# A complete raw-Bass kernel for the adaLN block: modulation, filter setup, a pipelined first norm and projection, a three-part bf16 Toeplitz long convolution, and a merged MLP and two-expert FFN pipeline

A Trainium2 kernel in raw Bass, reviewed for correctness before it was run.

## The reference

~~~python
import numpy as np
import jax
import jax.numpy as jnp
def _softmax(x, axis=-1):
    return jax.nn.softmax(x, axis=axis)
def _gelu(x):
    return jax.nn.gelu(x, approximate=True)
def _silu(x):
    return jax.nn.silu(x)
def _sigmoid(x):
    return jax.nn.sigmoid(x)
def _layernorm(x, axis=-1, eps=1e-05):
    m = jnp.mean(x, axis=axis, keepdims=True)
    v = jnp.var(x, axis=axis, keepdims=True)
    return (x - m) / jnp.sqrt(v + eps)
def _scatter_add(tgt, idx, src, axis=0):
    return tgt.at[idx].add(src)
def _segment_sum(src, seg, n):
    return jax.ops.segment_sum(src, seg, n)
kernel_name = 'mk_adaln_d1_jaxref_r8_5b7c06'
def setup_inputs(seed: int=0):
    np.random.seed(seed)
    _w = jnp.asarray
    def _L0_attn_setup():
        import jax, jax.numpy as jnp
        import numpy as np
        B, L, D, S, K, FF = (2, 512, 128, 16, 3, 336)
        EPS = 1e-06
        def rmsnorm(x, w):
            var = jnp.mean(x * x, axis=-1, keepdims=True)
            return x * jax.lax.rsqrt(var + EPS) * w
        key = jax.random.key(seed)
        ks = jax.random.split(key, 12)
        return {'u': jax.random.normal(ks[0], (B, L, D), jnp.float32), 'pre_norm_w': jnp.ones((D,), jnp.float32), 'in_proj_w': jax.random.normal(ks[1], (3 * D, D), jnp.float32) * D ** (-0.5), 'short_w': jax.random.normal(ks[2], (3 * D, 1, K), jnp.float32) * 0.3, 'short_b': jax.random.normal(ks[3], (3 * D,), jnp.float32) * 0.02, 'log_poles': -(jax.random.uniform(ks[4], (D, S, 1), jnp.float32) * 0.3 + 0.001), 'residues': jax.random.normal(ks[5], (D, S), jnp.float32) * S ** (-0.5), 'D_skip': jax.random.normal(ks[6], (D,), jnp.float32) * 0.02, 'out_proj_w': jax.random.normal(ks[7], (D, D), jnp.float32) * D ** (-0.5), 'post_norm_w': jnp.ones((D,), jnp.float32), 'l1_w': jax.random.normal(ks[8], (FF, D), jnp.float32) * D ** (-0.5), 'l2_w': jax.random.normal(ks[9], (FF, D), jnp.float32) * D ** (-0.5), 'l3_w': jax.random.normal(ks[10], (D, FF), jnp.float32) * FF ** (-0.5)}
    _L0_attn_in = _L0_attn_setup()
    def _L0_ffn_setup():
        import jax, jax.numpy as jnp
        import numpy as np
        D_MODEL = 128
        HIDDEN = 512
        N_ROUTING = 2
        key = jax.random.key(seed)
        ks = jax.random.split(key, 10)
        s = 0.02
        x = jax.random.normal(ks[0], (4, 512, D_MODEL), dtype=jnp.float32)
        gate_w = jax.random.normal(ks[1], (N_ROUTING, D_MODEL), dtype=jnp.float32) * s
        w1 = jax.random.normal(ks[2], (N_ROUTING, D_MODEL, HIDDEN), dtype=jnp.float32) * s
        b1 = jax.random.normal(ks[3], (N_ROUTING, HIDDEN), dtype=jnp.float32) * s
        w2 = jax.random.normal(ks[4], (N_ROUTING, HIDDEN, D_MODEL), dtype=jnp.float32) * s
        b2 = jax.random.normal(ks[5], (N_ROUTING, D_MODEL), dtype=jnp.float32) * s
        sw1 = jax.random.normal(ks[6], (D_MODEL, HIDDEN), dtype=jnp.float32) * s
        sb1 = jax.random.normal(ks[7], (HIDDEN,), dtype=jnp.float32) * s
        sw2 = jax.random.normal(ks[8], (HIDDEN, D_MODEL), dtype=jnp.float32) * s
        sb2 = jax.random.normal(ks[9], (D_MODEL,), dtype=jnp.float32) * s
        return {'x': x, 'gate_w': gate_w, 'w1': w1, 'b1': b1, 'w2': w2, 'b2': b2, 'sw1': sw1, 'sb1': sb1, 'sw2': sw2, 'sb2': sb2}
    _L0_ffn_in = _L0_ffn_setup()
    _L0_c = _w((lambda *s: np.random.randn(*s).astype(np.float32) * 0.05)(32, 128))
    _L0_wmod = _w((lambda *s: np.random.randn(*s).astype(np.float32) * 0.05)(128, 6 * 128) * 128 ** (-0.5))
    _d = {'L0_attn_u': _L0_attn_in['u'], 'L0_attn_pre_norm_w': _L0_attn_in['pre_norm_w'], 'L0_attn_in_proj_w': _L0_attn_in['in_proj_w'], 'L0_attn_short_w': _L0_attn_in['short_w'], 'L0_attn_short_b': _L0_attn_in['short_b'], 'L0_attn_log_poles': _L0_attn_in['log_poles'], 'L0_attn_residues': _L0_attn_in['residues'], 'L0_attn_D_skip': _L0_attn_in['D_skip'], 'L0_attn_out_proj_w': _L0_attn_in['out_proj_w'], 'L0_attn_post_norm_w': _L0_attn_in['post_norm_w'], 'L0_attn_l1_w': _L0_attn_in['l1_w'], 'L0_attn_l2_w': _L0_attn_in['l2_w'], 'L0_attn_l3_w': _L0_attn_in['l3_w'], 'L0_ffn_gate_w': _L0_ffn_in['gate_w'], 'L0_ffn_w1': _L0_ffn_in['w1'], 'L0_ffn_b1': _L0_ffn_in['b1'], 'L0_ffn_w2': _L0_ffn_in['w2'], 'L0_ffn_b2': _L0_ffn_in['b2'], 'L0_ffn_sw1': _L0_ffn_in['sw1'], 'L0_ffn_sb1': _L0_ffn_in['sb1'], 'L0_ffn_sw2': _L0_ffn_in['sw2'], 'L0_ffn_sb2': _L0_ffn_in['sb2'], 'L0_c': _L0_c, 'L0_wmod': _L0_wmod}
    _x0 = _d['L0_attn_u']
    _d['L0_attn_u'] = jax.random.normal(jax.random.fold_in(jax.random.key(seed), 1), (32, 256, 128), dtype=_x0.dtype)
    del _x0
    return _d
def reference(L0_attn_u, L0_attn_pre_norm_w, L0_attn_in_proj_w, L0_attn_short_w, L0_attn_short_b, L0_attn_log_poles, L0_attn_residues, L0_attn_D_skip, L0_attn_out_proj_w, L0_attn_post_norm_w, L0_attn_l1_w, L0_attn_l2_w, L0_attn_l3_w, L0_ffn_gate_w, L0_ffn_w1, L0_ffn_b1, L0_ffn_w2, L0_ffn_b2, L0_ffn_sw1, L0_ffn_sb1, L0_ffn_sw2, L0_ffn_sb2, L0_c, L0_wmod):
    def _L0_attn_ref(u, pre_norm_w, in_proj_w, short_w, short_b, log_poles, residues, D_skip, out_proj_w, post_norm_w, l1_w, l2_w, l3_w):
        import jax, jax.numpy as jnp
        import numpy as np
        B, L, D, S, K, FF = (2, 512, 128, 16, 3, 336)
        EPS = 1e-06
        def rmsnorm(x, w):
            var = jnp.mean(x * x, axis=-1, keepdims=True)
            return x * jax.lax.rsqrt(var + EPS) * w
        Lc = u.shape[1]
        z = rmsnorm(u, pre_norm_w) @ in_proj_w.T
        zc = z.transpose(0, 2, 1)
        z_pre = jax.lax.conv_general_dilated(zc, short_w, window_strides=(1,), padding=[(K - 1, 0)], dimension_numbers=('NCH', 'OIH', 'NCH'), feature_group_count=3 * D)
        z_pre = z_pre + short_b[None, :, None]
        x2, x1, v = jnp.split(z_pre, 3, axis=1)
        t = jnp.arange(Lc, dtype=jnp.float32)
        h = jnp.sum(residues[:, :, None] * jnp.exp(log_poles * t[None, None, :]), axis=1)
        xv = x1 * v
        n = 2 * Lc
        Xf = jnp.fft.rfft(xv, n=n)
        Hf = jnp.fft.rfft(h, n=n)
        yconv = jnp.fft.irfft(Xf * Hf[None], n=n)[..., :Lc]
        y = (yconv + xv * D_skip[None, :, None]) * x2
        y = y.transpose(0, 2, 1)
        y = y @ out_proj_w.T + u
        zm = rmsnorm(y, post_norm_w)
        mlp = jax.nn.gelu(zm @ l1_w.T) * (zm @ l2_w.T) @ l3_w.T
        return y + mlp
    def _L0_ffn_ref(x, gate_w, w1, b1, w2, b2, sw1, sb1, sw2, sb2):
        import jax, jax.numpy as jnp
        import numpy as np
        D_MODEL = 128
        HIDDEN = 512
        N_ROUTING = 2
        B, S, D = x.shape
        xf = x.reshape(-1, D)
        gate_scores = xf @ gate_w.T
        gate_probs = jax.nn.softmax(gate_scores, axis=-1)
        top1 = jnp.argmax(gate_probs, axis=-1)
        one_hot = jax.nn.one_hot(top1, N_ROUTING, dtype=xf.dtype)
        masked = xf[None, :, :] * one_hot.T[:, :, None]
        h = jax.nn.relu(jnp.einsum('end,edh->enh', masked, w1) + b1[:, None, :])
        expert_out = jnp.einsum('enh,ehd->end', h, w2) + b2[:, None, :]
        routing_output = expert_out.sum(axis=0)
        shared = jax.nn.relu(xf @ sw1 + sb1) @ sw2 + sb2
        return (routing_output + shared).reshape(B, S, D)
    x = L0_attn_u
    mod = (_silu(L0_c) @ L0_wmod).reshape(L0_c.shape[0], 6, 1, -1)
    sa, ca, ga, sb, cb, gb = (mod[:, 0], mod[:, 1], mod[:, 2], mod[:, 3], mod[:, 4], mod[:, 5])
    ga = (2 * (ga >= 0) - 1) * jnp.maximum(jnp.abs(ga), 0.25)
    gb = (2 * (gb >= 0) - 1) * jnp.maximum(jnp.abs(gb), 0.25)
    h = _layernorm(x, axis=-1) * (1 + ca) + sa
    x = x + ga * _L0_attn_ref(h, L0_attn_pre_norm_w, L0_attn_in_proj_w, L0_attn_short_w, L0_attn_short_b, L0_attn_log_poles, L0_attn_residues, L0_attn_D_skip, L0_attn_out_proj_w, L0_attn_post_norm_w, L0_attn_l1_w, L0_attn_l2_w, L0_attn_l3_w)
    h = _layernorm(x, axis=-1) * (1 + cb) + sb
    x = x + gb * _L0_ffn_ref(h, L0_ffn_gate_w, L0_ffn_w1, L0_ffn_b1, L0_ffn_w2, L0_ffn_b2, L0_ffn_sw1, L0_ffn_sb1, L0_ffn_sw2, L0_ffn_sb2)
    return x
_drawn_inputs = setup_inputs
def setup_inputs(seed=0):
    import zlib
    import numpy as np
    out = dict(_drawn_inputs(seed))
    spreads = {'L0_attn_pre_norm_w': (1.0, 0.2), 'L0_attn_post_norm_w': (1.0, 0.2)}
    factors = {'L0_attn_short_b': 6.381,
     'L0_attn_D_skip': 30.778,
     'L0_ffn_gate_w': 4.705,
     'L0_ffn_w1': 4.013,
     'L0_ffn_b1': 8.0,
     'L0_ffn_w2': 3.286,
     'L0_ffn_b2': 7.859,
     'L0_ffn_sw1': 4.058,
     'L0_ffn_sb1': 8.0,
     'L0_ffn_sw2': 3.283,
     'L0_ffn_sb2': 8.0}
    for name, (base, spread) in spreads.items():
        noise = np.random.default_rng([zlib.crc32(name.encode()), seed]).standard_normal(out[name].shape)
        drawn = base * np.exp(spread * noise) if base else spread * noise
        out[name] = jnp.asarray(drawn.astype(out[name].dtype))
    for name, factor in factors.items():
        out[name] = (out[name] * factor).astype(out[name].dtype)
    return out
~~~

## The kernel

A first version; none has passed the check yet.

The whole block runs on one core with hand-placed semaphores, and `res` and `x2T` stay in SBUF. Phase 1 normalises, projects and applies the short convolution in a software pipeline with lags 0 to 3. Phase 2 does the 256-tap convolution as Toeplitz matmuls on operands split into three bf16 parts. Phase 3 overlaps the mixer tail of group `s` with the FFN of group `s-1`, and large buffers are reused between phases to fit SBUF.

~~~python
from contextlib import ExitStack
import concourse.bass as bass
from concourse import mybir
F32 = mybir.dt.float32
BF16 = mybir.dt.bfloat16
ALU = mybir.AluOpType
ACT = mybir.ActivationFunctionType
ds = bass.ds
P = 128
LN_EPS = 1e-5
RMS_EPS = 1e-6
TILES = 4
GT = TILES * P
def pack_columns(widths):
    at, out = 0, {}
    for name, w in widths:
        out[name] = (at, at + w)
        at += w
    return out, at
def setup_columns(batch, poles, length):
    return pack_columns([("cT", batch), ("wmod", 6 * P), ("residues", poles), ("log_poles", poles), ("d_skip", 1),
                         ("short_w", 9), ("short_b", 3), ("pre_w", 1), ("post_w", 1), ("gate", 2),
                         ("ident", P), ("time", length)])
def weight_columns(ff, hidden):
    return pack_columns([("out", P), ("l1", ff), ("l2", ff), ("up", 3 * hidden), ("down", 3 * hidden), ("up_b", 3 * hidden // P)])
def adaln_block(nc, x, setup, win, weights, l3w, b2, out, batch, length, poles, ff, hidden):
    TOK = batch * length
    NG = TOK // GT
    NT = TOK // P
    SEQ = GT // length
    FFC = 3
    FW = ff // FFC
    UP = 3 * hidden // P
    CG = 8
    NCG = P // CG
    PARTS = 3
    REG = PARTS * CG * NT
    HW = 3 * P
    SLOTS = 4
    assert length == 2 * P and ff % FFC == 0 and FW <= P and NCG % SLOTS == 0
    sc, setup_w = setup_columns(batch, poles, length)
    wc, weights_w = weight_columns(ff, hidden)
    MOD = 7
    with ExitStack() as ctx:
        def sb(name, shape, dt=F32):
            return ctx.enter_context(nc.sbuf_tensor(name, shape, dt))
        def sem(name):
            return ctx.enter_context(nc.semaphore(name))
        bank = [ctx.enter_context(nc.psum_tensor(f"bank{i}", [P, 512], F32)) for i in range(8)]
        filt_dram = nc.dram_tensor("filter_parts", [P, PARTS * HW], BF16)
        mod_dram = nc.dram_tensor("modulation", [batch, MOD * P], F32)
        cst = sb("cst", [P, setup_w])
        win_sb = sb("win_sb", [P, 3 * P])
        w_sb = sb("w_sb", [P, weights_w])
        l3_sb = sb("l3_sb", [FW, FFC * P])
        gate_sb = sb("gate_sb", [P, P])
        res = sb("res", [P, TOK])
        x2T = sb("x2T", [P, TOK])
        xv = sb("xv", [P, NCG * REG], BF16)
        y_all = xv[:, :].bitcast(F32)
        toep_w = CG * PARTS * 2 * P
        big = sb("big", [P, SLOTS * toep_w // 2])
        toep = big[:, :].bitcast(BF16)
        def C(name):
            return cst[:, sc[name][0]:sc[name][1]]
        def W(name):
            return w_sb[:, wc[name][0]:wc[name][1]]
        ident = C("ident")
        silu_c = sb("silu_c", [P, batch])
        small = sb("small", [P, 64])
        mod1 = sb("mod1", [P, SEQ * 2 * P])
        stats1 = sb("stats1", [P, TILES * 6])
        mv1 = sb("mv1", [P, TILES * 2])
        rstd1 = sb("rstd1", [P, TILES])
        cent = sb("cent", [P, GT])
        sumsq1 = sb("sumsq1", [P, TILES])
        rms1 = sb("rms1", [P, TILES])
        half = sb("half", [P, TILES])
        hnorm = sb("hnorm", [P, GT])
        hT = sb("hT", [P, GT])
        acc1 = sb("acc1", [P, GT])
        accv = sb("accv", [P, GT])
        xvT = sb("xvT", [P, GT])
        rest = sb("rest", [P, GT])
        junk = sb("junk", [P, GT], BF16)
        decay = [y_all[:, i * length:(i + 1) * length] for i in range(4)]
        filt = y_all[:, 4 * length:5 * length]
        filt_r = [y_all[:, (5 + i) * length:(6 + i) * length] for i in range(2)]
        filt_p = xv[:, 14 * length:14 * length + PARTS * HW]
        mod_at = 8 * length * 2
        mod_sb = y_all[0:batch, mod_at:mod_at + MOD * P]
        bias2 = y_all[0:batch, mod_at + MOD * P:mod_at + (MOD + 3) * P]
        sign = y_all[0:batch, mod_at + (MOD + 3) * P:mod_at + (MOD + 5) * P]
        at = [0]
        def part(width, rows=P):
            at[0] += width
            return big[0:rows, at[0] - width:at[0]]
        hid = part(UP * GT)
        mlp = part(FFC * GT, FW)
        yx, y2, znorm, zT = part(GT), part(GT), part(GT), part(GT)
        yc = hnorm
        hn2, h2T, h2T1, h2T0 = acc1, accv, xvT, hT
        xin = rest[:, :]
        xin3 = xin.rearrange("p (t c) -> p t c", c=P)
        ffo2 = sb("ffo2", [P, GT])[:, :]
        mod3 = sb("mod3", [P, SEQ * 4 * P])
        modg = mod1[:, 0:SEQ * P]
        names = """setup_in win_in w_in x_in0 x_in1 mod_out filt_out silu mod_mm mod_ps mod_a mod_b mod_c mod_ready bias2_in half_set
        decay_done filt_acc filt_d filt_1 filt_2 filt_3 filt_4 filt_5 filt_ready win_scaled w_scaled gate_set
        mod1_in bn1 mvar1 veps1 rstd1_s cent_s h_s sumsq1_s meps1 rms1_s hnorm_s trh hT_s z_s acc_s tap1 conv_s
        xvT_s trx xv1_s rest_s xv2_s xv3_s
        conv_mm y_act y_dve
        yc_s trY yx_s up_mm up_act up_dve outp y2_s sumsq2 meps2 rms2 znorm_s trZ zT_s gelu_s mlp_s l3_mm a_s ag_s xn_s
        bn2 mvar2 veps2 rstd2_s cent2 h2_s trH h2T_s router x1_s x0_s down_mm ffo_s addb fin xin_in mod3_in modg_in stored""".split()
        S = {n: sem(n) for n in names}
        toep_in = [sem(f"toep_in{i}") for i in range(SLOTS)]
        passed = {str(e.engine): sem(f"passed{i}") for i, e in enumerate((nc.scalar, nc.vector, nc.gpsimd))}
        block = ctx.enter_context(nc.Block())
        x_tok = x.rearrange("(t p) c -> p t c", p=P)
        out_tok = out.rearrange("(t p) c -> p t c", p=P)
        res3 = res[:, :].rearrange("p (t c) -> p t c", c=P)
        def hold(engine, name, value):
            engine.wait_ge(S[name], value)
            engine.sem_inc(passed[str(engine.engine)], 1)
        def tok(s, j):
            return res[:, ds(s * GT + j * P, P)]
        def group(s):
            return res[:, ds(s * GT, GT)]
        def by_channel(ap):
            return ap.rearrange("p (j g c) -> p g c j", j=TILES, c=CG)
        def packed(ap):
            return ap.rearrange("p (g c j) -> p g c j", j=TILES, c=CG)
        def xv_part(n, s):
            v = xv[:, :].rearrange("p (g q) -> p g q", q=REG)[:, :, n * CG * NT:(n + 1) * CG * NT]
            return v.rearrange("p g (c t) -> p g c t", t=NT)[:, :, :, ds(s * TILES, TILES)]
        def y_group(s):
            v = y_all.rearrange("p (g q) -> p g q", q=REG // 2)[:, :, 0:CG * NT]
            return v.rearrange("p g (c t) -> p g c t", t=NT)[:, :, :, ds(s * TILES, TILES)]
        def mod_rows(first, count, s):
            v = mod_dram.ap()[ds(s * SEQ, SEQ), first * P:(first + count) * P]
            return bass.AP(tensor=v.tensor, offset=v.offset, ap=[[0, P]] + [list(d) for d in v.ap])
        def mod_tile(t, row, rows, b):
            at = (b * rows + row) * P
            return t[:, at:at + P]
        P1_LAG = 3
        def phase1(engine, step):
            for s in range(P1_LAG):
                step(s)
            with engine.Fori(P1_LAG, NG) as s:
                step(s, True)
            for s in range(NG, NG + P1_LAG):
                step(s)
        def has(s, g_lag, loop):
            return loop or 0 <= s - g_lag < NG
        def phase3(engine, step):
            step(0, True, False)
            with engine.Fori(1, NG) as s:
                step(s, True, True)
            step(NG, False, True)
        KS = UP + 2 * FFC
        UB = bank[4:8]
        def up_filled(s, k):
            return s * KS - UP + k + 1
        def up_emptied(s, k):
            return s * (KS // 2) - UP // 2 + k // 2 + 1
        @block.sync
        def _(sp):
            sp.dma_start(cst[:, :], setup).then_inc(S["setup_in"], 16)
            sp.dma_start(res3[:, 0:P1_LAG * TILES, :], x_tok[:, 0:P1_LAG * TILES, :]).then_inc(S["x_in0"], 16)
            b2_all = bass.AP(tensor=b2.tensor, offset=0, ap=[[0, batch], [1, 3 * P]])
            sp.dma_start(bias2, b2_all).then_inc(S["bias2_in"], 16)
            sp.dma_start(win_sb[:, :], win).then_inc(S["win_in"], 16)
            sp.dma_start(res3[:, P1_LAG * TILES:, :], x_tok[:, P1_LAG * TILES:, :]).then_inc(S["x_in1"], 16)
            sp.dma_start(w_sb[:, :], weights).then_inc(S["w_in"], 16)
            sp.dma_start(l3_sb[:, :], l3w).then_inc(S["w_in"], 16)
            sp.wait_ge(S["mod_ready"], 1)
            sp.dma_start(mod_dram.ap(), mod_sb).then_inc(S["mod_out"], 16)
            sp.wait_ge(S["mod_out"], 16)
            sp.dma_start(mod1[:, :], mod_rows(0, 2, 0)).then_inc(S["mod1_in"], 16)
            sp.wait_ge(S["filt_ready"], 1)
            sp.dma_start(filt_dram.ap(), filt_p).then_inc(S["filt_out"], 16)
            sp.wait_ge(S["filt_out"], 16)
            def load_toeplitz(cg, slot):
                src = filt_dram.ap()[ds(cg * CG, CG), 0:1]
                rows = bass.AP(tensor=src.tensor, offset=src.offset, ap=[[1, P], [HW, CG * PARTS], [1, 2 * P]])
                dst = toep[:, slot * toep_w:(slot + 1) * toep_w].rearrange("p (r k) -> p r k", k=2 * P)
                sp.dma_start(dst, rows).then_inc(toep_in[slot], 16)
            for slot in range(SLOTS):
                load_toeplitz(slot, slot)
            def load_mod1(s):
                sp.wait_ge(S["h_s"], s)
                sp.dma_start(mod1[:, :], mod_rows(0, 2, s)).then_inc(S["mod1_in"], 16)
            with sp.Fori(1, NG) as s:
                load_mod1(s)
            with sp.Fori(1, NCG // SLOTS) as r:
                for slot in range(SLOTS):
                    sp.wait_ge(S["conv_mm"], (r - 1) * SLOTS + slot + 1)
                    load_toeplitz(r * SLOTS + slot, slot)
            sp.wait_ge(S["xv3_s"], NG)
            sp.dma_start(xin3, x_tok[:, 0:TILES, :]).then_inc(S["xin_in"], 16)
            sp.dma_start(mod3[:, :], mod_rows(2, 4, 0)).then_inc(S["mod3_in"], 16)
            def step(s, mixer, ffn, last=False):
                if mixer and not last:
                    sp.wait_ge(S["xn_s"], s + 1)
                    sp.dma_start(xin3, x_tok[:, ds((s + 1) * TILES, TILES), :]).then_inc(S["xin_in"], 16)
                    sp.wait_ge(S["addb"], s + 1)
                    sp.dma_start(mod3[:, :], mod_rows(2, 4, s + 1)).then_inc(S["mod3_in"], 16)
                if ffn:
                    sp.wait_ge(S["fin"], s)
                    sp.dma_start(out_tok[:, ds((s - 1) * TILES, TILES), :], res3[:, ds((s - 1) * TILES, TILES), :]).then_inc(S["stored"], 16)
                if mixer:
                    if ffn:
                        sp.wait_ge(S["ffo_s"], s)
                    sp.dma_start(modg, mod_rows(6, 1, s)).then_inc(S["modg_in"], 16)
            step(0, True, False)
            with sp.Fori(1, NG - 1) as s:
                step(s, True, True)
            step(NG - 1, True, True, last=True)
            step(NG, False, True)
            sp.wait_ge(S["stored"], 16 * NG)
        @block.scalar
        def _(act):
            act.wait_ge(S["setup_in"], 16)
            act.activation(silu_c[:, :], C("cT"), ACT.Silu).then_inc(S["silu"], 1)
            for n in range(poles):
                if n >= 4:
                    act.wait_ge(S["filt_acc"], n - 3)
                lp = C("log_poles")[:, n:n + 1]
                act.activation(decay[n % 4], C("time"), ACT.Exp, scale=lp).then_inc(S["decay_done"], 1)
            def step(s, loop=False):
                if has(s, 1, loop):
                    hold(act, "h_s", s)
                    for j in range(TILES):
                        i = act.activation(junk[:, j * P:(j + 1) * P], tok(s - 1, j), ACT.Square, accum_out=sumsq1[:, j:j + 1])
                    i.then_inc(S["sumsq1_s"], 1)
                if has(s, 2, loop):
                    for n, (k, dst) in enumerate(((1, acc1[:, :]), (2, accv[:, :]), (0, x2T[:, ds((s - 2) * GT, GT)]))):
                        hold(act, "z_s", (s - 2) * 3 + n + 1)
                        if n < 2 and has(s, 3, loop):
                            hold(act, "xvT_s", s - 2)
                        act.activation(dst, bank[1 + n][:, :], ACT.Identity, scale=C("short_w")[:, 3 * k + 2:3 * k + 3],
                                       bias=C("short_b")[:, k:k + 1]).then_inc(S["acc_s"], 1)
                if has(s, 1, loop):
                    hold(act, "rms1_s", s)
                    if has(s, 2, loop):
                        hold(act, "trh", s - 1)
                    for j in range(TILES):
                        i = act.activation(hnorm[:, j * P:(j + 1) * P], tok(s - 1, j), ACT.Copy, scale=rms1[:, j:j + 1])
                    i.then_inc(S["hnorm_s"], 1)
                    act.wait_ge(S["trh"], s)
                    if has(s, 2, loop):
                        act.wait_ge(S["z_s"], (s - 1) * 3)
                    act.activation(hT[:, :], bank[0][:, :], ACT.Copy).then_inc(S["hT_s"], 1)
                if has(s, 3, loop):
                    hold(act, "trx", s - 2)
                    act.activation(xv_part(0, s - 3), by_channel(bank[4][:, :]), ACT.Copy).then_inc(S["xv1_s"], 1)
            phase1(act, step)
            def put(cg, b):
                hold(act, "conv_mm", cg + 1)
                act.activation(y_all[:, ds(cg * (REG // 2), CG * NT)], bank[4 + b][:, :], ACT.Copy).then_inc(S["y_act"], 1)
            with act.Fori(0, NCG // SLOTS) as r:
                for b in range(0, SLOTS, 2):
                    put(r * SLOTS + b, b)
            def relu(s, k):
                act.wait_ge(S["up_mm"], up_filled(s, k))
                act.activation(hid[:, k * GT:(k + 1) * GT], UB[k % 4][:, :], ACT.Relu,
                               bias=W("up_b")[:, k:k + 1]).then_inc(S["up_act"], 1)
            def step3(s, mixer, ffn):
                if ffn:
                    for k in (0, 2, 4):
                        relu(s, k)
                if mixer:
                    act.wait_ge(S["y2_s"], s + 1)
                    for j in range(TILES):
                        i = act.activation(junk[:, j * P:(j + 1) * P], y2[:, j * P:(j + 1) * P], ACT.Square, accum_out=sumsq1[:, j:j + 1])
                    i.then_inc(S["sumsq2"], 1)
                if ffn:
                    relu(s, 6)
                if mixer:
                    act.wait_ge(S["rms2"], s + 1)
                    for j in range(TILES):
                        i = act.activation(znorm[:, j * P:(j + 1) * P], y2[:, j * P:(j + 1) * P], ACT.Copy, scale=rms1[:, j:j + 1])
                    i.then_inc(S["znorm_s"], 1)
                if ffn:
                    relu(s, 8)
                if mixer:
                    act.wait_ge(S["trZ"], s + 1)
                    act.activation(zT, bank[1][:, :], ACT.Copy).then_inc(S["zT_s"], 1)
                if ffn:
                    relu(s, 10)
                if mixer:
                    for n in range(FFC):
                        k = UP + 2 * n
                        act.wait_ge(S["up_mm"], up_filled(s, k))
                        act.activation(mlp[:, n * GT:(n + 1) * GT], UB[k % 4][0:FW, :], ACT.Gelu_apprx_tanh).then_inc(S["up_act"], 1)
                    act.wait_ge(S["trH"], s + 1)
                    act.activation(h2T[:, :], bank[0][:, :], ACT.Copy).then_inc(S["h2T_s"], 1)
            phase3(act, step3)
        @block.vector
        def _(dve):
            dve.wait_ge(S["setup_in"], 16)
            dve.wait_ge(S["mod_mm"], 1)
            m = bank[5][0:batch, :]
            m2 = bank[6][0:batch, 0:2 * P]
            def row(n, count=1):
                return mod_sb[:, n * P:(n + count) * P]
            dve.wait_ge(S["bias2_in"], 16)
            dve.tensor_scalar(row(0), m[:, P:2 * P], 1.0, None, ALU.add)
            dve.tensor_copy(row(1), m[:, 0:P])
            dve.tensor_scalar(row(3), m2[:, 0:P], 1.0, None, ALU.add)
            dve.tensor_copy(row(4), m[:, 3 * P:4 * P])
            dve.tensor_scalar(sign[:, 0:P], m[:, 2 * P:3 * P], 0.0, 2.0, ALU.is_ge, ALU.mult)
            dve.tensor_scalar(sign[:, P:2 * P], m2[:, P:2 * P], 0.0, 2.0, ALU.is_ge, ALU.mult)
            dve.tensor_copy(row(2), m[:, 2 * P:3 * P])
            dve.tensor_copy(row(6), m2[:, P:2 * P])
            dve.tensor_tensor(bias2[:, 0:P], bias2[:, 0:P], bias2[:, P:2 * P], ALU.add).then_inc(S["mod_a"], 1)
            dve.wait_ge(S["mod_a"], 1)
            dve.tensor_tensor(bias2[:, 0:P], bias2[:, 0:P], bias2[:, 2 * P:3 * P], ALU.add)
            dve.tensor_scalar(sign, sign, -1.0, None, ALU.add)
            for n in (2, 6):
                i = dve.scalar_tensor_tensor(row(n), row(n), -1.0, row(n), ALU.mult, ALU.max)
            i.then_inc(S["mod_b"], 1)
            dve.wait_ge(S["mod_b"], 1)
            for n, at_s in ((2, 0), (6, P)):
                i = dve.scalar_tensor_tensor(row(n), row(n), 0.25, sign[:, at_s:at_s + P], ALU.max, ALU.mult)
            i.then_inc(S["mod_c"], 1)
            dve.wait_ge(S["mod_c"], 1)
            dve.tensor_tensor(row(5), row(6), bias2[:, 0:P], ALU.mult).then_inc(S["mod_ready"], 1)
            for n in range(poles):
                dve.wait_ge(S["decay_done"], n + 1)
                r = C("residues")[:, n:n + 1]
                if n == 0:
                    dve.tensor_scalar(filt, decay[0], r, None, ALU.mult).then_inc(S["filt_acc"], 1)
                else:
                    dve.wait_ge(S["filt_acc"], n)
                    dve.scalar_tensor_tensor(filt, decay[n % 4], r, filt, ALU.mult, ALU.add).then_inc(S["filt_acc"], 1)
            dve.memset(filt_p, 0.0).then_inc(S["filt_d"], 1)
            dve.wait_ge(S["filt_acc"], poles)
            dve.tensor_tensor(filt[:, 0:1], filt[:, 0:1], C("d_skip"), ALU.add).then_inc(S["filt_d"], 1)
            dve.wait_ge(S["filt_d"], 2)
            taps = [filt_p[:, n * HW + P - 1:n * HW + P - 1 + length] for n in range(PARTS)]
            dve.tensor_copy(taps[0], filt).then_inc(S["filt_1"], 1)
            dve.wait_ge(S["filt_1"], 1)
            dve.tensor_tensor(filt_r[0], filt, taps[0], ALU.subtract).then_inc(S["filt_2"], 1)
            dve.wait_ge(S["filt_2"], 1)
            dve.tensor_copy(taps[1], filt_r[0]).then_inc(S["filt_3"], 1)
            dve.wait_ge(S["filt_3"], 1)
            dve.tensor_tensor(taps[2], filt_r[0], taps[1], ALU.subtract).then_inc(S["filt_ready"], 1)
            dve.wait_ge(S["win_in"], 16)
            dve.tensor_scalar(win_sb[:, :], win_sb[:, :], C("pre_w"), None, ALU.mult).then_inc(S["win_scaled"], 1)
            dve.tensor_tensor(small[:, 0:1], C("gate")[:, 1:2], C("gate")[:, 0:1], ALU.subtract).then_inc(S["gate_set"], 1)
            dve.wait_ge(S["w_in"], 32)
            l12 = w_sb[:, wc["l1"][0]:wc["l2"][1]]
            dve.tensor_scalar(l12, l12, C("post_w"), None, ALU.mult).then_inc(S["w_scaled"], 1)
            dve.wait_ge(S["gate_set"], 1)
            dve.tensor_scalar(gate_sb[:, :], C("time")[:, 0:P], 0.0, small[:, 0:1], ALU.mult, ALU.add).then_inc(S["gate_set"], 1)
            dve.wait_ge(S["mod_out"], 16)
            dve.wait_ge(S["filt_out"], 16)
            def normalise(s, veps, dst, mean, rstd, rows, scale_row, shift_row, tag):
                for j in range(TILES):
                    i = dve.scalar_tensor_tensor(cent[:, j * P:(j + 1) * P], tok(s, j), mean[:, 2 * j:2 * j + 1],
                                                 mod_tile(rows, scale_row[0], scale_row[1], j * P // length),
                                                 ALU.subtract, ALU.mult)
                i.then_inc(S[tag], 1)
                dve.wait_ge(S[tag], s + 1)
                for j in range(TILES):
                    i = dve.scalar_tensor_tensor(dst(j), cent[:, j * P:(j + 1) * P], rstd[:, j:j + 1],
                                                 mod_tile(rows, shift_row[0], shift_row[1], j * P // length),
                                                 ALU.mult, ALU.add)
                return i
            def statistics(s, bn, mvar):
                for j in range(TILES):
                    i = dve.bn_stats(stats1[:, 6 * j:6 * j + 6], tok(s, j))
                i.then_inc(S[bn], 1)
                hold(dve, bn, s + 1)
                for j in range(TILES):
                    i = dve.bn_aggr(mv1[:, 2 * j:2 * j + 2], stats1[:, 6 * j:6 * j + 6])
                i.then_inc(S[mvar], 1)
            def step(s, loop=False):
                if has(s, 0, loop):
                    dve.wait_ge(S["x_in0"], 16)
                    if loop:
                        dve.wait_ge(S["x_in1"], 16)
                    statistics(s, "bn1", "mvar1")
                if has(s, 3, loop):
                    dve.wait_ge(S["xv1_s"], s - 2)
                    if has(s, 4, loop):
                        dve.wait_ge(S["xv3_s"], s - 3)
                    dve.tensor_tensor(packed(rest[:, :]), by_channel(bank[4][:, :]), xv_part(0, s - 3),
                                      ALU.subtract).then_inc(S["rest_s"], 1)
                if has(s, 2, loop):
                    def tap(n, lag):
                        k = (1, 2, 0)[n]
                        dst = (acc1[:, :], accv[:, :], x2T[:, ds((s - 2) * GT, GT)])[n]
                        v = dst.rearrange("p (b t) -> p b t", t=length)[:, :, lag:length]
                        z = bank[1 + n][:, :].rearrange("p (b t) -> p b t", t=length)[:, :, 0:length - lag]
                        return dve.scalar_tensor_tensor(v, z, C("short_w")[:, 3 * k + 2 - lag:3 * k + 3 - lag], v,
                                                        ALU.mult, ALU.add)
                    for n in range(3):
                        dve.wait_ge(S["acc_s"], (s - 2) * 3 + n + 1)
                        tap(n, 1).then_inc(S["tap1"], 1)
                        if n == 1 or n == 2:
                            m = 0 if n == 1 else 1
                            dve.wait_ge(S["tap1"], (s - 2) * 3 + m + 1)
                            tap(m, 2).then_inc(S["conv_s"], 1)
                    dve.wait_ge(S["tap1"], (s - 2) * 3 + 3)
                    tap(2, 2).then_inc(S["conv_s"], 1)
                if has(s, 0, loop):
                    dve.wait_ge(S["rstd1_s"], s + 1)
                    dve.wait_ge(S["mod1_in"], (s + 1) * 16)
                    normalise(s, None, lambda j: tok(s, j), mv1, rstd1, mod1, (0, 2), (1, 2), "cent_s").then_inc(S["h_s"], 1)
            phase1(dve, step)
            def put(cg, b):
                dve.wait_ge(S["conv_mm"], cg + 1)
                dve.tensor_copy(y_all[:, ds(cg * (REG // 2), CG * NT)], bank[4 + b][:, :]).then_inc(S["y_dve"], 1)
            with dve.Fori(0, NCG // SLOTS) as r:
                for b in range(1, SLOTS, 2):
                    put(r * SLOTS + b, b)
            def relu(s, k):
                dve.wait_ge(S["up_mm"], up_filled(s, k))
                dve.tensor_scalar(hid[:, k * GT:(k + 1) * GT], UB[k % 4][:, :], W("up_b")[:, k:k + 1], 0.0,
                                  ALU.add, ALU.max).then_inc(S["up_dve"], 1)
            def per_sequence(t, row, rows):
                v = t[:, :].rearrange("p (b r c) -> p b r c", b=SEQ, r=rows)[:, :, row:row + 1, :]
                return v.to_broadcast([P, SEQ, TILES // SEQ, P])
            def tiles(ap):
                return ap.rearrange("p (b q c) -> p b q c", b=SEQ, c=P)
            def step3(s, mixer, ffn):
                if mixer:
                    dve.wait_ge(S["trY"], s + 1)
                    dve.tensor_tensor(yx, bank[0][:, :], x2T[:, ds(s * GT, GT)], ALU.mult).then_inc(S["yx_s"], 1)
                if ffn:
                    for k in (1, 3):
                        relu(s, k)
                if mixer:
                    dve.wait_ge(S["outp"], s + 1)
                    dve.tensor_tensor(y2, bank[2][:, :], group(s), ALU.add).then_inc(S["y2_s"], 1)
                if ffn:
                    for k in (5, 7, 9, 11):
                        relu(s, k)
                if mixer:
                    for n in range(FFC):
                        k = UP + 2 * n + 1
                        dve.wait_ge(S["up_mm"], up_filled(s, k))
                        dve.wait_ge(S["up_act"], up_emptied(s, k - 1))
                        m = mlp[:, n * GT:(n + 1) * GT]
                        dve.tensor_tensor(m, UB[k % 4][0:FW, :], m, ALU.mult).then_inc(S["up_dve"], 1)
                    dve.wait_ge(S["l3_mm"], s + 1)
                    dve.tensor_tensor(y2, bank[2][:, :], y2, ALU.add).then_inc(S["a_s"], 1)
                    dve.wait_ge(S["a_s"], s + 1)
                    dve.wait_ge(S["mod3_in"], (s + 1) * 16)
                    dve.tensor_tensor(tiles(y2), tiles(y2), per_sequence(mod3, 0, 4), ALU.mult).then_inc(S["ag_s"], 1)
                    dve.wait_ge(S["ag_s"], s + 1)
                    dve.wait_ge(S["xin_in"], (s + 1) * 16)
                    dve.tensor_tensor(group(s), y2, xin, ALU.add).then_inc(S["xn_s"], 1)
                    hold(dve, "xn_s", s + 1)
                    statistics(s, "bn2", "mvar2")
                    dve.wait_ge(S["rstd2_s"], s + 1)
                    normalise(s, None, lambda j: hn2[:, j * P:(j + 1) * P], mv1, rstd1, mod3, (1, 4), (2, 4), "cent2").then_inc(S["h2_s"], 1)
                if ffn:
                    dve.wait_ge(S["down_mm"], s)
                    dve.wait_ge(S["modg_in"], s * 16)
                    v = modg.rearrange("p (b r c) -> p b r c", b=SEQ, r=1).to_broadcast([P, SEQ, TILES // SEQ, P])
                    dve.tensor_tensor(tiles(ffo2), tiles(bank[3][:, :]), v, ALU.mult).then_inc(S["ffo_s"], 1)
                if mixer:
                    dve.wait_ge(S["router"], s + 1)
                    dve.scalar_tensor_tensor(h2T1[:, :], bank[1][:, :], 0.0, h2T[:, :], ALU.is_gt, ALU.mult).then_inc(S["x1_s"], 1)
            phase3(dve, step3)
        @block.gpsimd
        def _(pool):
            pool.memset(half[:, :], -0.5).then_inc(S["half_set"], 1)
            pool.wait_ge(S["half_set"], 1)
            pool.wait_ge(S["mod_out"], 16)
            def inverse_root(dst, src, mul, eps, mid, done, n):
                pool.tensor_scalar(dst, src, mul, eps, ALU.mult, ALU.add).then_inc(S[mid], 1)
                pool.wait_ge(S[mid], n)
                pool.tensor_tensor(dst, dst, half[:, :], ALU.pow).then_inc(S[done], 1)
            var = mv1[:, :].rearrange("p (j k) -> p j k", k=2)[:, :, 1]
            def step(s, loop=False):
                if has(s, 0, loop):
                    hold(pool, "mvar1", s + 1)
                    if has(s, 1, loop):
                        hold(pool, "h_s", s)
                    inverse_root(rstd1[:, :], var, 1.0, LN_EPS, "veps1", "rstd1_s", s + 1)
                if has(s, 1, loop):
                    hold(pool, "sumsq1_s", s)
                    if has(s, 2, loop):
                        hold(pool, "hnorm_s", s - 1)
                    inverse_root(rms1[:, :], sumsq1[:, :], 1.0 / P, RMS_EPS, "meps1", "rms1_s", s)
                if has(s, 2, loop):
                    pool.wait_ge(S["conv_s"], (s - 2) * 3 + 2)
                    if has(s, 3, loop):
                        pool.wait_ge(S["trx"], s - 2)
                    a, v, dst = (t[:, :].rearrange("p (j t) -> p j t", t=P) for t in (acc1, accv, xvT))
                    pool.tensor_tensor(dst[:, :, ::-1], a, v, ALU.mult).then_inc(S["xvT_s"], 1)
                if has(s, 3, loop):
                    pool.wait_ge(S["rest_s"], s - 2)
                    pool.tensor_copy(xv_part(1, s - 3), packed(rest[:, :])).then_inc(S["xv2_s"], 1)
                    pool.wait_ge(S["xv2_s"], s - 2)
                    pool.tensor_tensor(xv_part(2, s - 3), packed(rest[:, :]), xv_part(1, s - 3), ALU.subtract).then_inc(S["xv3_s"], 1)
            phase1(pool, step)
            def copy_y(s):
                pool.tensor_copy(by_channel(yc[:, :]), y_group(s)).then_inc(S["yc_s"], 1)
            pool.wait_ge(S["y_act"], NCG // 2)
            pool.wait_ge(S["y_dve"], NCG // 2)
            copy_y(0)
            def step3(s, mixer, ffn, last=False):
                if mixer:
                    hold(pool, "sumsq2", s + 1)
                    inverse_root(rms1[:, :], sumsq1[:, :], 1.0 / P, RMS_EPS, "meps2", "rms2", s + 1)
                    if not last:
                        pool.wait_ge(S["trY"], s + 1)
                        copy_y(s + 1)
                    hold(pool, "mvar2", s + 1)
                    inverse_root(rstd1[:, :], var, 1.0, LN_EPS, "veps2", "rstd2_s", s + 1)
                    pool.wait_ge(S["h2_s"], s + 1)
                    for j in range(TILES):
                        i = pool.tensor_tensor(tok(s, j), tok(s, j), mod_tile(mod3, 3, 4, j * P // length), ALU.add)
                    i.then_inc(S["addb"], 1)
                if ffn:
                    pool.wait_ge(S["ffo_s"], s)
                    pool.wait_ge(S["addb"], s)
                    pool.tensor_tensor(group(s - 1), group(s - 1), ffo2, ALU.add).then_inc(S["fin"], 1)
                if mixer:
                    pool.wait_ge(S["x1_s"], s + 1)
                    pool.tensor_tensor(h2T0[:, :], h2T[:, :], h2T1[:, :], ALU.subtract).then_inc(S["x0_s"], 1)
            step3(0, True, False)
            with pool.Fori(1, NG - 1) as s:
                step3(s, True, True)
            step3(NG - 1, True, True, last=True)
            step3(NG, False, True)
        @block.tensor
        def _(pe):
            pe.wait_ge(S["silu"], 1)
            pe.matmul(bank[5][0:batch, :], silu_c[:, :], C("wmod")[:, 0:512], start=True, stop=True)
            pe.matmul(bank[6][0:batch, 0:256], silu_c[:, :], C("wmod")[:, 512:768], start=True, stop=True).then_inc(S["mod_mm"], 1)
            pe.wait_ge(S["win_scaled"], 1)
            def transposes(dst, src):
                for j in range(TILES):
                    i = pe.transpose(dst[:, j * P:(j + 1) * P], src[:, j * P:(j + 1) * P], ident)
                return i
            def step(s, loop=False):
                if has(s, 1, loop):
                    pe.wait_ge(S["hnorm_s"], s)
                    if has(s, 2, loop):
                        pe.wait_ge(S["hT_s"], s - 1)
                    transposes(bank[0], hnorm).then_inc(S["trh"], 1)
                    pe.wait_ge(S["hT_s"], s)
                    for n, k in enumerate((1, 2, 0)):
                        if has(s, 2, loop):
                            pe.wait_ge(S["conv_s"], (s - 2) * 3 + n + 1)
                        pe.matmul(bank[1 + n][:, :], win_sb[:, k * P:(k + 1) * P], hT[:, :], start=True, stop=True).then_inc(S["z_s"], 1)
                if has(s, 2, loop):
                    pe.wait_ge(S["xvT_s"], s - 1)
                    if has(s, 3, loop):
                        pe.wait_ge(S["rest_s"], s - 2)
                    transposes(bank[4], xvT).then_inc(S["trx"], 1)
            phase1(pe, step)
            pe.wait_ge(S["xv3_s"], NG)
            with pe.Fori(0, NCG // SLOTS) as r:
                for slot in range(SLOTS):
                    pe.wait_ge(toep_in[slot], (r + 1) * 16)
                    if slot % 2 == 0:
                        pe.wait_ge(S["y_act"], r * 2 + slot // 2)
                    else:
                        pe.wait_ge(S["y_dve"], r * 2 + slot // 2)
                    dst = bank[4 + slot][:, :].rearrange("p (c b h) -> p c b h", c=CG, h=2)
                    for c in range(CG):
                        T = toep[:, slot * toep_w + c * PARTS * 2 * P:slot * toep_w + (c + 1) * PARTS * 2 * P]
                        first = True
                        for part_t in range(PARTS):
                            for part_x in range(PARTS - part_t):
                                at_x = (r * SLOTS + slot) * REG + part_x * CG * NT + c * NT
                                last = part_t == PARTS - 1
                                rows = xv[:, ds(at_x, NT)].rearrange("p (b h) -> p b h", h=2)
                                t0 = part_t * 2 * P
                                pe.matmul(dst[:, c, :, :], T[:, t0:t0 + P], rows, start=first, stop=False,
                                          skip_group_check=True)
                                i = pe.matmul(dst[:, c, :, 1], T[:, t0 + P:t0 + 2 * P], rows[:, :, 0], start=False,
                                              stop=last, skip_group_check=True)
                                first = False
                    i.then_inc(S["conv_mm"], 1)
            pe.wait_ge(S["w_scaled"], 1)
            pe.wait_ge(S["gate_set"], 2)
            def up_free(s, k):
                before = (s, k - 4) if k >= 4 else (s - 1, KS - 2 + k if k < 2 else KS - 6 + k)
                if isinstance(s, int) and s == 0 and k - 4 < UP:
                    return
                pe.wait_ge(S["up_act" if k % 2 == 0 else "up_dve"], up_emptied(*before))
            def up(s, k, src):
                up_free(s, k)
                pe.matmul(UB[k % 4][:, :], W("up")[:, k * P:(k + 1) * P], src, start=True, stop=True).then_inc(S["up_mm"], 1)
            def down(tile, done):
                for n in range(UP):
                    i = pe.matmul(bank[3][:, tile * P:(tile + 1) * P], hid[:, n * GT + tile * P:n * GT + (tile + 1) * P],
                                  W("down")[:, n * P:(n + 1) * P], start=n == 0, stop=n == UP - 1)
                if done:
                    i.then_inc(S["down_mm"], 1)
            def step3(s, mixer, ffn):
                if mixer:
                    pe.wait_ge(S["yc_s"], s + 1)
                    if ffn:
                        pe.wait_ge(S["h2T_s"], s)
                    transposes(bank[0], yc).then_inc(S["trY"], 1)
                if ffn:
                    for k in range(0, 4):
                        up(s, k, h2T[:, :])
                if mixer:
                    pe.wait_ge(S["yx_s"], s + 1)
                    if ffn:
                        pe.wait_ge(S["a_s"], s)
                    for j in range(TILES):
                        i = pe.matmul(bank[2][:, j * P:(j + 1) * P], yx[:, j * P:(j + 1) * P], W("out"), start=True, stop=True)
                    i.then_inc(S["outp"], 1)
                if ffn:
                    pe.wait_ge(S["x1_s"], s)
                    for k in range(4, 8):
                        up(s, k, h2T1[:, :])
                if mixer:
                    pe.wait_ge(S["znorm_s"], s + 1)
                    transposes(bank[1], znorm).then_inc(S["trZ"], 1)
                if ffn:
                    pe.wait_ge(S["x0_s"], s)
                    for k in range(8, 12):
                        up(s, k, h2T0[:, :])
                if mixer:
                    pe.wait_ge(S["zT_s"], s + 1)
                    for k in range(UP, KS):
                        n, second = (k - UP) // 2, (k - UP) % 2
                        w = W("l2" if second else "l1")
                        up_free(s, k)
                        pe.matmul(UB[k % 4][0:FW, :], w[:, n * FW:(n + 1) * FW], zT, start=True, stop=True).then_inc(S["up_mm"], 1)
                if ffn:
                    pe.wait_ge(S["up_act"], up_emptied(s, UP - 2))
                    pe.wait_ge(S["up_dve"], up_emptied(s, UP - 1))
                    if not (isinstance(s, int) and s == 1):
                        pe.wait_ge(S["ffo_s"], s - 1)
                    down(0, False)
                if mixer:
                    pe.wait_ge(S["up_dve"], up_emptied(s, KS - 1))
                    pe.wait_ge(S["y2_s"], s + 1)
                    for j in range(TILES):
                        for n in range(FFC):
                            i = pe.matmul(bank[2][:, j * P:(j + 1) * P], mlp[:, n * GT + j * P:n * GT + (j + 1) * P],
                                          l3_sb[:, n * P:(n + 1) * P], start=n == 0, stop=n == FFC - 1)
                    i.then_inc(S["l3_mm"], 1)
                if ffn:
                    down(1, False)
                    down(2, False)
                if mixer:
                    pe.wait_ge(S["h2_s"], s + 1)
                    pe.wait_ge(S["yx_s"], s + 1)
                    transposes(bank[0], hn2).then_inc(S["trH"], 1)
                if ffn:
                    down(3, True)
                if mixer:
                    pe.wait_ge(S["h2T_s"], s + 1)
                    pe.matmul(bank[1][:, :], gate_sb[:, :], h2T[:, :], start=True, stop=True).then_inc(S["router"], 1)
            phase3(pe, step3)
def kernel(**inputs):
    import numpy as np
    import concourse.bacc as bacc
    from concourse.bass_utils import run_bass_kernel_spmd
    a = {k.removeprefix("L0_"): np.asarray(v) for k, v in inputs.items()}
    u = a["attn_u"]
    batch, length, d = u.shape
    poles, ff, hidden = a["attn_residues"].shape[1], a["attn_l1_w"].shape[0], a["ffn_sw1"].shape[1]
    f = np.float32
    def chunks(w, rows):
        return w.reshape(-1, rows, w.shape[-1]).transpose(1, 0, 2).reshape(rows, -1)
    setup = np.concatenate([
        a["c"].T, a["wmod"], a["attn_residues"], a["attn_log_poles"][:, :, 0], a["attn_D_skip"][:, None],
        chunks(a["attn_short_w"][:, 0, :], d), a["attn_short_b"].reshape(3, d).T, a["attn_pre_norm_w"][:, None],
        a["attn_post_norm_w"][:, None], a["ffn_gate_w"].T, np.eye(d, dtype=f),
        np.broadcast_to(np.arange(length, dtype=f), (d, length))], axis=1)
    ups = [a["ffn_sw1"], a["ffn_w1"][1], a["ffn_w1"][0]]
    downs = [a["ffn_sw2"], a["ffn_w2"][1], a["ffn_w2"][0]]
    up_b = [a["ffn_sb1"], a["ffn_b1"][1], a["ffn_b1"][0]]
    weights = np.concatenate([a["attn_out_proj_w"].T, a["attn_l1_w"].T, a["attn_l2_w"].T] + ups
                             + [chunks(w, P) for w in downs] + [b.reshape(-1, P).T for b in up_b], axis=1)
    arrays = {
        "x": u.reshape(batch * length, d), "setup": setup, "win": a["attn_in_proj_w"].T, "weights": weights,
        "l3w": chunks(a["attn_l3_w"].T, ff // 3), "b2": np.concatenate([a["ffn_b2"].reshape(-1), a["ffn_sb2"]]),
    }
    arrays = {k: np.ascontiguousarray(v) for k, v in arrays.items()}
    nc = bacc.Bacc("TRN2", target_bir_lowering=False, num_devices=1)
    aps = {k: nc.dram_tensor(k, v.shape, mybir.dt.from_np(v.dtype), kind="ExternalInput").ap() for k, v in arrays.items()}
    out = nc.dram_tensor("out", (batch * length, d), F32, kind="ExternalOutput").ap()
    adaln_block(nc, aps["x"], aps["setup"], aps["win"], aps["weights"], aps["l3w"], aps["b2"], out,
                batch, length, poles, ff, hidden)
    r = run_bass_kernel_spmd(nc, [arrays], core_ids=[0])
    return r.results[0]["out"].reshape(batch, length, d)
~~~

## The check

The check is the build for the chip, then a run in the instruction-level simulator with its race detector on. The run must end, and the outputs must be finite and agree with the reference within bounds. The ways it can end:

A. it passes
B. a data race: two accesses to the same memory (SBUF, PSUM or DRAM) that nothing orders, a PSUM bank conflict among them
C. a semaphore race: a wait that different increments can meet, or an increment or clear that is not ordered with a wait and can change what the wait sees
D. deadlock or hang: instructions wait on each other for ever, whether the build finds the cycle, the simulator stops, or the run times out
E. NaN or inf turns up in an output or on the way
F. wrong values: finite, but they differ from the reference by more than the check allows
G. a read of memory that was never written or still holds another tile's data, or an access out of bounds
H. the build refuses the kernel: no space, an operand or instruction that the hardware rules do not allow, or a check of the builder such as low-precision accumulation
I. the chip stops the program with an error

## The review, before the run

Numbers used: TOK=8192, NG=16, NT=64, FW=112, UP=12, KS=18, NCG=16, REG=1536.

**Space.** The SBUF tensors add up to 212,020 B per partition. About 212,992 B are usable (224 KiB less the descriptor scratch, per the Trainium skill's SBUF page), so it fits with under 1 KiB spare. The phase-3 parts of `big` take 9728 of 12288 columns. The kernel uses 8 PSUM banks and 100 semaphores.

**Phase 1 order, steady trip s.**
- DVE waits `xv1_s >= s-2`, the last act of ACT's trip s. ACT reaches it using `trx >= s-2` from PE trip s-1 and `rms1_s >= s`, which, of DVE's work in trip s, needs only the statistics DVE issued first. PE's z matmuls then wait for `conv_s`. No cycle.
- `bank[1+n]`: ACT reads, `acc_s`, DVE taps, `conv_s` = 3(s-2)+n+1, PE. `conv_s` increments in n order.
- `bank[4]`: PE, `trx`, ACT, `xv1_s`, DVE, `rest_s`, PE. ACT and DVE never read it together.
- `acc1`/`accv` are held by `xvT_s`, `hnorm` by `trh`, `hT` by `z_s`, `rest` by `xv3_s`, `mod1` by `h_s`. Python steps 0–2 and 16–18 keep the same counts.
- Setup scratch inside `xv` is protected: DVE waits `mod_out` and `filt_out` before phase 1, and later writers follow DVE.

**Convolution.** `T[p,m]` = h[p+m-127], and `dst[:, :, ::-1]` puts t=127-p on partition p, so the sum is h[m-t]x[t]. The second matmul gives h[128+m-t] for half 1. The largest DRAM index is 147454 of 147456. Channel groups share a bank, but each finishes before the next `start`. A start clears written bits for the whole bank, not data (the skill's PSUM page), so this is sound. Bank reuse waits `y_act`/`y_dve` >= 2r + slot//2, which covers the earlier evacuation. `y_all` overwrites only parts 0 and 1 of a `cg` already covered by `conv_mm`.

**Phase 3 counts.** `up_filled(0,12)`=1 and `up_filled(1,0)`=7. `up_emptied(15,16)`=138, which is 15·9+3. Each parity drains 9 per trip. `up_free` for k=0..3 names k=16, 17, 14, 15 of the previous trip, which are the right banks. At s=0 the early return covers k=12..15 only.
- Bank 0: `yx_s`, then `h2T_s`. Bank 1: `zT_s`, then `x1_s`. Bank 2: `y2_s`, then `a_s`. Bank 3: `ffo_s`.
- `h2T`, `h2T1` and `h2T0` are overwritten only after trH or the router, which follow the `up` matmuls in PE order.
- `ffo2` is rewritten after `down_mm`, which follows PE's wait on `x0_s`; pool signals that after `fin`.
- At step 16 PE omits the `h2T_s` wait, but step 15 already waited `h2T_s >= 16` before the router.
- `mod3` reloads after `addb`, `xin` after `xn_s`, `modg` after `ffo_s`. Each DMA semaphore being waited has one transfer in flight, or the wait takes the full total (`w_in` 32, `stored` 256).

**Same-engine read-after-write.** `bn1`, `cent_s`, `tap1`, `a_s`, `ag_s`, `meps1`, `xv2_s` and `addb` are each waited. The second read of `y2` is covered because PE waits `y2_s` before `l3_mm`.

**Numerics.** Modulation row order, sign and floor, the sum of both expert biases, masking before `w1`, tanh gelu and D_skip folded into tap 0 all match the reference. Six of nine bf16 products keep near-fp32 accuracy. A router flip needs a score difference near 1e-6, which is unlikely over 8192 tokens.

**Least trust.** Operand forms the builder must accept: `sp.dma_start(mod1[:, :], mod_rows(0, 2, s))` pairs [128,512] with [128,2,256], while the DMAs without `mod_rows` match shapes. It also rebuilds an AP from a register-dependent `v.offset`. The negative step and `ALU.pow` on GpSimd are smaller risks of the same kind. None contradicts a stated rule.

A 0.56, B 0.08, C 0.03, D 0.05, E 0.02, F 0.09, G 0.03, H 0.13, I 0.01

Forecast: A.

## The result

The version passed the check.

## Why

The pass comes from one run of the check. The reasons below are read from the code, and every slip named is not run.

**Phase 1 order on the vector engine.** In trip s the vector engine issues `statistics(s, "bn1", "mvar1")` before `dve.wait_ge(S["xv1_s"], s - 2)`. ACT posts that count at the end of its own trip s, behind `hold(act, "rms1_s", s)`. Pool posts `rms1_s` behind `hold(pool, "mvar1", s + 1)`. With the statistics placed after the `xv1_s` wait, the vector engine would wait on ACT, ACT on pool and pool on the vector engine: a deadlock.

**Convolution banks.** Each bank holds eight channels. Every channel issues one matmul with `first` true and finishes its 12 matmuls before the next channel starts. A later start clears the written bits of the finished channels, but nothing more is added to them. With channels interleaved inside a bank, open partial sums would be overwritten.

**Results over operands.** `y_all` and `xv` are the same bytes. A result takes 512 fp32 columns, which are 1024 of the group's 1536 bf16 columns. `hold(act, "conv_mm", cg + 1)` and its vector counterpart wait until PE has read that whole group. Waiting for `cg` instead would let the copy read a bank still being filled and overwrite operands still in use.

**Phase 3 counts.** `s * KS - UP + k + 1` gives 1 to 6 for k=12..17 in trip 0, and 7 for k=0 in trip 1. Without `- UP`, ACT in trip 0 would wait for 13. PE would have filled four banks and stopped in `up_free(0, 16)`, waiting for ACT's first drain: a deadlock. Each parity drains 3, then 15 times 9, then 6, which is 144; `up_emptied(16, 10)` is also 144. Two k that share a bank share a parity, so one engine alone drains each bank.

**Memory reuse between phases.** The phase-3 parts of `big` lie over the Toeplitz slots. Their first write, `yx`, follows `trY`. That follows `yc_s`, which pool posts after `y_act` and `y_dve` reach 8 each, so all convolution matmuls have ended. The setup scratch inside `xv` is kept by the vector engine's waits on `mod_out` and `filt_out` before phase 1.

**Space and addresses.** The tensors sum to 212,020 B per partition, and the build accepted that. The highest Toeplitz read is 120·1152 + 127 + 23·384 + 255 = 147454, inside 147456 elements.

**Numerics.** The split keeps the six products with `part_x < PARTS - part_t`. `ALU.is_gt` against 0.0 sends ties to expert 0, as argmax does. The unchosen expert still contributes `relu(b1) @ w2`, because masking zeroes its input and not its bias.

**Operand forms.** The pass shows that the build and simulator take `mod_rows` with a register offset and unequal shapes, `ALU.pow` on gpsimd, and the reversed `dst[:, :, ::-1]`.

**Not settled.** The run does not show the size of the error, whether any token changed expert, or which waits are redundant. Some are: before `k` = 0 of a trip, PE has already waited for `up_emptied(s, KS - 1)` in the previous one, and that vector step waited for ACT's drain of k=16.

## On a chip

A simulator pass leaves open the accuracy of the activation functions on the chip: the Trainium skill's page on ScalarE activation LUTs describes them as piecewise cubics and gives a measured error of up to 165 ULP for exp on inputs in [1,2); here exp builds the filter, from arguments that are zero or negative. Nothing shown says how the simulator evaluates them, or how close any router score lies to zero.

## The review in hindsight

The forecast was right. What decided it was following each engine through a trip of phase 1 and noting that, of the vector engine's work in that trip, `rms1_s` needs only the statistics "DVE issued first", then checking the `up_filled` and `up_emptied` values at trip 0, the first loop trip and the last loop trip. Those are places where a pipeline with prologue, loop and epilogue can hang; the tail totals were left to be worked out.

The place it trusted least, the operand forms around `mod_rows`, turned out to be accepted. That doubt was reasonable: no line of the kernel could close it, only the builder's answer.

The review is thin on the phase-3 bank guards: it lists them by semaphore name with little of the count behind each. The counts do hold when worked through, so no bank guard is missing.

## What to carry to other kernels

When stages of several groups share one trip, list each engine's waits in code order and look for a wait whose supplier needs something the waiter issues later in the same trip. Work semaphore formulas out with numbers at the first trip, the first loop trip and the last one, and compare the final totals. Where several accumulations share a PSUM bank and quadrant, check that each is complete before the next start, because a start clears the written bits of that whole bank in the quadrants it writes. Where buffers alias across phases, find the chain from the last old access to each engine's first new write.
